# A change to a kernel

A Trainium2 kernel in Tile for eight cores. Each change is traced through the code before it is run; then its result is given, and at the end why.

## The inputs

From the reference program:

~~~python
kernel_name = 'mk_seq_postln_d1_jaxref_r8_63142f'
~~~

The reference program's inputs, by name, type and shape, before any split over the cores:

~~~text
L0_attn_x: bfloat16 [16, 512, 128]
L0_attn_Wq: bfloat16 [128, 128]
L0_attn_bq: bfloat16 [128]
L0_attn_Wk: bfloat16 [128, 128]
L0_attn_bk: bfloat16 [128]
L0_attn_Wv: bfloat16 [128, 128]
L0_attn_bv: bfloat16 [128]
L0_attn_Wo: bfloat16 [128, 128]
L0_attn_bo: bfloat16 [128]
L0_ffn_Wg: bfloat16 [128, 8]
L0_ffn_We: bfloat16 [8, 128, 128]
L0_ffn_be: bfloat16 [8, 128]
~~~

## The kernel

This version passes the check below. Parts that the changes do not touch are left out, as marked.

~~~python
import numpy as np
import ml_dtypes
from collections import deque
from contextlib import ExitStack
import concourse.bass as bass
from concourse import mybir
BF = mybir.dt.bfloat16
F32 = mybir.dt.float32
AF = mybir.ActivationFunctionType
OP = mybir.AluOpType
AX = mybir.AxisListType
ET = mybir.EngineType
bf16 = ml_dtypes.bfloat16
def input_shard_spec():
    return {"L0_attn_x": (("core_a", "core_b", "hbm"), None, None)}
def _consts():
    c = {}
    I = np.eye(128, dtype=np.float32)
    R = np.zeros((128, 128), np.float32)
    for h in range(16):
        for d in range(8):
            if d < 4:
                R[h * 8 + d + 4, h * 8 + d] = -1.0
            else:
                R[h * 8 + d - 4, h * 8 + d] = 1.0
    C = I - 1.0 / 128
    row0 = np.zeros((128, 128), np.float32)
    row0[0] = 1.0
    c["mats"] = np.concatenate([I, R], 1).astype(bf16)
    c["mats2"] = np.concatenate([C, np.zeros((128, 16)), row0], 1).astype(bf16)
    theta = 1250.0 ** (-2.0 * np.arange(4) / 8)
    pos = np.arange(1, 513)
    ang = theta[:, None].astype(np.float32) * pos[None, :].astype(np.float32)
    cos = np.tile(np.cos(ang), (32, 1))
    sin = np.tile(np.sin(ang), (32, 1))
    s = 1 / np.sqrt(8.0)
    cs = np.stack([cos * s, sin * s, cos, sin], 1).astype(bf16)
    c["cs"] = np.stack([cs[:, :, :256], cs[:, :, 256:]], 0)
    km = np.zeros((128, 8), np.float32)
    for p in range(128):
        km[p, p % 64 // 8] = 1
    c["km"] = km
    return c
def kernel(tc, ins, outs):
    nc = tc.nc
    K = _consts()
    x, out = ins["L0_attn_x"], outs[0]
    d_mats = nc.inline_tensor(K["mats"], name="c_mats")
    d_mats2 = nc.inline_tensor(K["mats2"], name="c_mats2")
    d_cs = nc.inline_tensor(K["cs"], name="c_cs")
    d_km = nc.inline_tensor(K["km"], name="c_km")
    W = {k: ins["L0_attn_" + k] for k in ("Wq", "Wk", "Wv", "Wo", "bq", "bk", "bv", "bo")}
    with ExitStack() as es:
        cp = es.enter_context(tc.sbuf_pool(name="const", bufs=1))
# ... lines 55 to 57 left out
        M_BUFS = {"m": 2, "l": 1, "s": 2}
        LO, HI = 1e-30, 1e30
        U = [(0, 0, (0, 1)), (0, 1, (0, 1)), (1, 0, (0, 1)), (1, 1, (0,)), (1, 1, (1,))]
# ... lines 61 to 64 left out
        mats = cp.tile([128, 256], BF, name="mats")
        ident, rotm = mats[:, 0:128], mats[:, 128:256]
        M = cp.tile([128, 272], BF, name="M")
        cen, row0 = M[:, 0:128], M[:, 144:272]
        xsA = cp.tile([128, 4, 2, 128], BF, name="xsA")
        xs = [xsA[:, u] for u in range(4)]
        w_sb = {k: cp.tile([128, 128], BF, name="w" + k) for k in ("Wq", "Wk", "Wv", "Wo")}
        cs = [cp.tile([128, 4, 256], BF, name=f"cs{i}") for i in range(2)]
        km = cp.tile([128, 8], F32, name="km")
        we = cp.tile([128, 8, 128], BF, name="we")
        bcol = {k: cp.tile([128, 1], BF, name="c" + k) for k in ("bq", "bk", "bv", "bo")}
        beS = cp.tile([128, 2, 128], BF, name="beS")
        def ldx(eng, u):
            eng.dma_start(out=xs[u], in_=x[u // 2, (u % 2) * 256:(u % 2) * 256 + 256].rearrange("(t p) d -> p t d", p=128))
        def ldb(eng, k):
            eng.dma_start(out=bcol[k][:], in_=W[k].rearrange("(p o) -> p o", o=1))
        nc.sync.dma_start(out=mats[:], in_=d_mats[:, :])
        nc.scalar.dma_start(out=w_sb["Wq"][:], in_=W["Wq"][:, :])
        ldx(nc.sync, 0)
        nc.scalar.dma_start(out=w_sb["Wk"][:], in_=W["Wk"][:, :])
        ldb(nc.sync, "bq")
        ldb(nc.scalar, "bk")
        nc.scalar.preload_act_table_set("natural_log_exp_and_others")
        nc.sync.dma_start(out=cs[0][:], in_=d_cs[0])
        nc.sync.dma_start(out=km[:], in_=d_km[:, :])
        nc.sync.dma_start(out=w_sb["Wv"][:], in_=W["Wv"][:, :])
        ldx(nc.sync, 1)
        nc.sync.dma_start(out=cs[1][:], in_=d_cs[1])
        ldx(nc.sync, 2)
        ldx(nc.sync, 3)
        nc.sync.dma_start(out=M[:], in_=d_mats2[:, :])
        nc.sync.dma_start(out=M[:, 128:136], in_=ins["L0_ffn_Wg"][:, :])
        nc.sync.dma_start(out=w_sb["Wo"][:], in_=W["Wo"][:, :])
        ldb(nc.sync, "bv")
        ldb(nc.sync, "bo")
        xall = cp.tile([128, 8, 1024], BF, name="xall")
        rsA = cp.tile([128, 8, 16], F32, name="rsA")
        fl = cp.tile([128, 8], F32, name="fl")
        flall = cp.tile([128, 8, 8], F32, name="flall")
        nc.gpsimd.memzero(fl[:])
        va = [cp.tile([128, 2, 16, 9], BF, name=f"va{u}") for u in range(4)]
        kM = [cp.tile([128, 8, 256], BF, name=f"kM{u}") for u in range(4)]
        epsc = cp.tile([128, 2], F32, name="epsc")
        onesm = cp.tile([128, 512], BF, name="onesm")
        nc.vector.memset(onesm[:], 1.0)
        nc.vector.memset(epsc[:, 0:1], 1e-5)
        nc.vector.memset(epsc[:, 1:2], 1e-10)
        nc.gpsimd.memset(va[0][:], 1.0)
        nc.gpsimd.memzero(kM[2][:])
        nc.gpsimd.memset(va[2][:], 1.0)
        nc.gpsimd.memset(va[1][:], 1.0)
        nc.gpsimd.memset(va[3][:], 1.0)
        nc.gpsimd.dma_start(out=we[:], in_=ins["L0_ffn_We"].rearrange("e d h -> d e h"))
        nc.gpsimd.memzero(beS[:])
        for i in range(2):
            nc.gpsimd.dma_start(out=beS[8 * i:8 * i + 8, i, :], in_=ins["L0_ffn_be"][:, :])
        dr = es.enter_context(tc.tile_pool(name="dram", bufs=1, space=bass.MemoryType.DRAM))
        kc = dr.tile([128, 256], BF, name="kc")
        kd = dr.tile([128, 2048], BF, name="kd")
        nc.sync.dma_start(out=kd[:], in_=kM[2][:].rearrange("p h c -> p (h c)"))
        kd_diag = [bass.AP(kd[:].tensor, kd[:].offset + g * 64 * 2048, [[8 * 2048 + 256, 8], [2048, 8], [1, 256]]) for g in range(2)]
        d_disp = [dr.tile([16, 128], BF, name=f"d_disp{i}") for i in range(3)]
        dispB = [cp.tile([128, 16, 128], BF, name=f"dispB{i}") for i in range(3)]
        dpad = [cp.tile([128, 128], BF, name=f"dpad{i}") for i in range(5)]
        for t in dpad:
            nc.gpsimd.memzero(t[:])
        brow = cp.tile([128, 144], BF, name="brow")
        nc.gpsimd.memzero(brow[:])
        wqT = cp.tile([128, 256], BF, name="wqT")
        wkT = cp.tile([128, 256], BF, name="wkT")
        wvT = cp.tile([128, 128], BF, name="wvT")
        woM = cp.tile([128, 144], BF, name="woM")
        brot = cp.tile([128, 2], F32, name="brot")
        bres = cp.tile([128, 1], F32, name="bres")
        xT = [cp.tile([128, 256], BF, name=f"xT{u}") for u in range(4)]
        qT = [cp.tile([128, 256], BF, name=f"qT{u}") for u in range(4)]
        oT = [cp.tile([128, 256], BF, name=f"oT{i}") for i in range(4)]
        res = [cp.tile([128, 2, 128], BF, name=f"res{i}") for i in range(4)]
        every = [cp.tile([128, 8, 256], BF, name=f"every{i}") for i in range(4)]
        def mk(u, slots, kb):
            b, H, qts = U[u]
            qs = [q for q in qts if 2 * H + q >= kb]
            w = 128 * len(qs)
            n = 512 // w
            return [(u, [(8 * f + r, kb, 512 * f + i * w, w) for i, r in enumerate(slots[g:g + n]) for f in range(2)])
                    for g in range(0, len(slots), n)]
        lo, hi = list(range(4)), list(range(4, 8))
        S = []
        for u, hd, kbs in ((0, lo, (0, 1)), (0, hi, (0, 1)), (1, lo, (0, 1)), (2, lo, (0, 1)), (2, hi, (0, 1)),
                           (1, hi, (0, 1)), (1, lo, (2, 3)), (1, hi, (2, 3)),
                           (3, lo, (2, 0, 1)), (3, hi, (2, 0, 1)), (4, lo, (3, 0, 1, 2)), (4, hi, (3, 0, 1, 2))):
            for kb in kbs:
                S += mk(u, hd, kb)
        clk = {"PE": 1.7, "ACT": 0.0, "DVE": 3.0, "SP": 0.0, "Pool": 0.0}
        exps = [0]
        LAT = 0.22
        def free_act(t):
            return exps[0] >= len(S) and max(t, clk["ACT"]) + 1.0 < max(t, clk["DVE"]) + 0.6
        m_live = {"m": [], "l": [], "s": []}
        late = []
        have = {('q', 0), ('k', 0)}
        def mt(shape, dt=F32, nm="m", tag="m"):
            if exps[0] >= len(S) and use_s(tag):
                tag = "s"
            lv = m_live[tag]
            n = M_BUFS[tag]
            assert len(lv) < n or not lv[-n]
            lv.append(True)
            if tag == "s":
                return (tag, len(lv) - 1), ps_s.tile(shape, dt, name=nm, tag="sc")
            return (tag, len(lv) - 1), (ps_m if tag == "m" else ps_l).tile(shape, dt, name=nm, tag=tag)
        m_time = {}
        def tag_time(tag, cnt=1):
            t = 0.0
            lv = m_live[tag]
            for i in range(cnt):
                j = len(lv) + i - M_BUFS[tag]
                if j >= 0:
                    if lv[j]:
                        return None
                    t = max(t, m_time.get((tag, j), 0.0))
            return t
        def use_s(tag):
            a, b = tag_time(tag), tag_time("s")
            return a is None or (b is not None and b < a)
        def mfree(ix):
            m_live[ix[0]][ix[1]] = False
        def wprep(k, dst, n, act, tag="m"):
            ix, p = mt([128, 512], tag=tag)
            nc.tensor.matmul(p[:, :n], w_sb[k][:], mats[:, :n], start=True, stop=True)
            if act:
                nc.scalar.copy(dst[:], p[:, :n])
            else:
                nc.vector.tensor_copy(out=dst[:], in_=p[:, :n])
            mfree(ix)
        def prep_late():
# ... lines 201 to 204 left out
            nc.vector.tensor_copy(out=M[:, 128:136], in_=p[:, :8])
            nc.vector.tensor_tensor(M[:, 136:144], p[:, :8], M[:, 128:136], op=OP.subtract)
            mfree(ix)
            yield "PE", 0.15, 1
# ... lines 209 to 219 left out
            yield "DVE", 0.3, 0
            nc.vector.tensor_copy(out=brow[:1, :144], in_=p[:1, :144])
            nc.vector.tensor_copy(out=bres[:], in_=p[:, 256:257])
            mfree(ix)
            late.append(True)
        def xpose_pe(w):
            ix, p = mt([128, 2, 128], BF, "mt")
            for i in range(2):
                nc.tensor.transpose(p[:, i], xs[w][:, i], ident)
            return ix, p
        def xpose_dve(w, ixp):
            ix, p = ixp
            nc.vector.tensor_copy(out=xT[w][:], in_=p[:].rearrange("a b c -> a (b c)"))
            mfree(ix)
        def rope_mm(w, src):
            ix, p = mt([128, 2, 256])
            for r in range(2):
                nc.tensor.matmul(p[:, r], src[:, r * 128:(r + 1) * 128], xT[w][:], start=True, stop=True)
            return ix, p
        def rope_dve(w, ixp, dst, bk, bi, ci):
            ix, p = ixp
            t = wk.tile([128, 2, 256], BF, name="ropet")
            for r in range(2):
                bias = bcol[bk][:] if r == 0 else brot[:, bi:bi + 1]
                nc.vector.scalar_tensor_tensor(t[:, r], p[:, r], bias, cs[w % 2][:, ci + r], op0=OP.add, op1=OP.mult)
            nc.vector.tensor_add(dst, t[:, 0], t[:, 1])
            mfree(ix)
        kk = [cp.tile([128, 256], BF, name=f"kk{w}") for w in range(4)]
        def mask(w, r):
            nc.vector.tensor_scalar(kM[w][:, r], kk[w][:], km[:, r:r + 1], None, op0=OP.mult)
        def masks(w):
            if w in (1, 3):
                clk["SP"] = max(clk["SP"], clk["DVE"]) + 5.5
                nc.sync.dma_start(out=kc[:], in_=kk[w][:])
                for g in range(2):
                    nc.sync.dma_start(out=kd_diag[g], in_=kc[64 * g:64 * g + 64, :].rearrange("(h j) c -> h j c", j=8))
                nc.sync.dma_start(out=kM[w][:], in_=kd[:].rearrange("p (h c) -> p h c", c=256))
                return
            for r in range(4):
                mask(w, r)
            for h in (4, 12, 5, 13, 6, 14, 7, 15):
                clk["SP"] = max(clk["SP"], clk["DVE"]) + 0.56
                nc.sync.dma_start(out=kM[w][8 * h:8 * h + 8, h % 8], in_=kk[w][8 * h:8 * h + 8, :])
        def v_pe(w):
            ix, p = mt([128, 2, 128])
            for kb in range(2):
                nc.tensor.matmul(p[:, kb], xT[w][:, kb * 128:(kb + 1) * 128], wvT[:], start=True, stop=True)
            return ix, p
        def v_dve(w, ixp):
            ix, p = ixp
            nc.vector.tensor_copy(out=va[w][:, :, :, 0:8], in_=p[:].rearrange("p k (h d) -> p k h d", d=8))
            mfree(ix)
        def proj_x(w):
            yield "PE", 0.14, 1
            a = xpose_pe(w)
            yield "DVE", 0.2, 0
            xpose_dve(w, a)
        def proj_q(w):
            yield "PE", 0.27, 1
            pq = rope_mm(w, wqT)
            yield "DVE", 1.1, 0
            rope_dve(w, pq, qT[w][:], "bq", 0, 0)
            have.add(("q", w))
        def proj_k(w):
            yield "PE", 0.27, 1
            pk = rope_mm(w, wkT)
            yield "DVE", 1.1 + (0.8 if w == 2 else 0), 0
            rope_dve(w, pk, kk[w][:], "bk", 1, 2)
            masks(w)
            have.add(("k", w))
        def proj_v(w):
            yield "PE", 0.14, 1
            a = v_pe(w)
            yield "DVE", 0.33, 0
            v_dve(w, a)
        def proj(w):
            yield from proj_x(w)
            if w == 1:
                yield from proj_q(w)
            else:
                yield from proj_k(w)
                yield from proj_q(w)
                yield from proj_v(w)
        def proj_kv(w):
            yield from proj_k(w)
            yield from proj_v(w)
        def guard():
            mm = cp.tile([128, 2], F32, name="gmm")
            rsv = rsA[:].rearrange("p a h -> p (a h)")
            yield "DVE", 0.5, 0
            nc.vector.reduce_max(mm[:, 0:1], rsv, axis=AX.X)
            nc.vector.tensor_reduce(mm[:, 1:2], rsv, op=OP.min, axis=AX.X)
            nc.gpsimd.tensor_scalar(mm[:, 0:1], mm[:, 0:1], HI, None, op0=OP.is_le)
            nc.gpsimd.tensor_scalar(mm[:, 1:2], mm[:, 1:2], LO, None, op0=OP.is_ge)
            nc.gpsimd.tensor_tensor(fl[:, 0:1], mm[:, 0:1], mm[:, 1:2], op=OP.mult)
            with tc.collective(replica_groups=[list(range(8))], shared_outs=[flall[:]], sems=1) as cc:
                (recv,) = cc.sems
                inc = cc.remote_dma_broadcast_einops(flall[:], fl[:], remote_sem=recv, repeat="R p f -> S p R f")
                cc.wait_inc(recv, inc, acquire=[flall[:]])
            yield "DVE", 0.2, 0, True, clk["DVE"] + 6.5
            flm = cp.tile([128, 1], BF, name="flm")
            nc.vector.tensor_reduce(flm[:], flall[:, :, 0], op=OP.min, axis=AX.X)
            yield "PE", 0.1, 1
            ix, p = mt([1, 1])
# ... lines 324 to 327 left out
        fli = cp.tile([1, 1], mybir.dt.int32, name="fli")
        def post(u, tail=False):
# ... lines 330 to 339 left out
            on = wk.tile([128, 2, 16, 8], BF, name="on")[:, :nt]
# ... lines 341 to 361 left out
        def ffn(xTu, oTu, nt, dp, rs_t, tail=False, j=None):
            B = [128, nt, 8]
            xv = xTu.rearrange("d (p i) -> d i p", i=nt)
            ov = oTu.rearrange("d (p i) -> d i p", i=nt)
            def centre():
                ix, p = mt([128, 512])
                nc.tensor.matmul(p[:, :128 * nt], cen, xv, start=True, stop=False)
                nc.tensor.matmul(p[:, :128 * nt], woM[:, 0:128], ov, start=False, stop=True)
                return ix, p
# ... lines 371 to 381 left out
            lg = sm.tile([128, 2, 8], F32, name="lg")[:, :nt]
            st = sm.tile([128, 2, 6], F32, name="st")[:, :nt]
            mv = sm.tile([128, 2, 2], F32, name="mv")[:, :nt]
# ... lines 385 to 391 left out
            top = sm.tile([128, 2, 8], F32, name="top")[:, :nt]
            for i in range(nt):
                nc.vector.max(top[:, i], lg[:, i])
            e = sm.tile([128, 2, 8], F32, name="e")[:, :nt]
# ... lines 396 to 398 left out
            lnv = sm.tile([128, 2], F32, name="lnv")[:, :nt]
            rstd = sm.tile([128, 2], F32, name="rstd")[:, :nt]
            std = sm.tile([128, 2], F32, name="std")[:, :nt]
            nc.scalar.activation(lnv, mv[:, :, 1], AF.Ln, bias=epsc[:, 0:1])
            nc.scalar.activation(rstd, lnv, AF.Exp, scale=-0.5)
            ee = sm.tile([128, 2, 8], F32, name="ee")[:, :nt]
# ... lines 405 to 413 left out
            rcT = wk.tile([128, 256], BF, name="rcT")
# ... lines 415 to 419 left out
            def we_mm():
                i, eh = blocks.pop(0)
                ix, p = mt([128, 4, 128], tag="s" if tail else "m")
                nc.tensor.matmul(p[:], rcv[:, i], we[:, eh * 4:eh * 4 + 4], start=True, stop=True)
                pend.append((ix, p, i, eh))
# ... lines 425 to 429 left out
            em = sm.tile([128, 2, 8], F32, name="em")[:, :nt]
            den = sm.tile([128, 2], F32, name="den")[:, :nt]
# ... lines 432 to 434 left out
            rden = sm.tile([128, 2], F32, name="rden")[:, :nt]
            nc.vector.reciprocal(rden, den)
            boosts.clear() if j is None else boosts.pop(3 + j, None)
            dT = sm.tile([128, 128], BF, name="dT")
# ... lines 439 to 442 left out
            else:
                disp = sm.tile([128, 2, 8], F32, name="disp")[:, :nt]
            nc.vector.tensor_tensor(disp, em, rden.unsqueeze(2).to_broadcast(B), op=OP.mult)
            nc.vector.tensor_tensor(dp[:, 0:8 * nt].rearrange("p (a b) -> p a b", b=8), disp, std.unsqueeze(2).to_broadcast(B), op=OP.mult)
            if j is not None:
# ... lines 448 to 457 left out
                prod = wk.tile([128, 2, 8, 128], BF, name="prod")
# ... lines 459 to 474 left out
            prod = wk.tile([128, 2, 8, 128], BF, name="prod")
# ... lines 476 to 516 left out
        def ffn_end(nt, ix, acc, mv, rs_t):
            yield "DVE", 0.35 + 0.28 * nt, 0
            st2 = sm.tile([128, 2, 6], F32, name="st2")[:, :nt]
            mv2 = sm.tile([128, 2, 2], F32, name="mv2")[:, :nt]
# ... lines 521 to 524 left out
            vv = sm.tile([128, 2], F32, name="vv")[:, :nt]
            nc.vector.scalar_tensor_tensor(vv, mv[:, :, 1], 1e-5, mv2[:, :, 1], op0=OP.mult, op1=OP.add)
            early = exps[0] < len(S) - 3
            if early:
                cc2 = wk.tile([128, 2, 128], F32, name="cc2")[:, :nt]
                for i in range(nt):
                    nc.vector.tensor_scalar(cc2[:, i], acc[:, i], mv2[:, i, 0:1], None, op0=OP.subtract)
                mfree(ix)
                clk["DVE"] += 0.3 * nt
            yield "ACT", 0.43, 0
            nc.scalar.activation(vv, vv, AF.Ln, bias=epsc[:, 1:2])
            rstd2 = sm.tile([128, 2], F32, name="rstd2")[:, :nt]
            nc.scalar.activation(rstd2, vv, AF.Exp, scale=-0.5)
            yield "DVE", (0.2 if early else 0.32) * nt, 0
            for i in range(nt):
                if early:
                    nc.vector.tensor_scalar(rs_t[:, i], cc2[:, i], rstd2[:, i:i + 1], None, op0=OP.mult)
                else:
                    nc.vector.tensor_scalar(rs_t[:, i], acc[:, i], mv2[:, i, 0:1], rstd2[:, i:i + 1], op0=OP.subtract, op1=OP.mult)
            if not early:
                mfree(ix)
        pts = {}
        blk = {}
        po_t = {}
        done_g = set()
        cnt_u = {u: 16 * len(U[u][2]) for u in range(len(U))}
        def emit_scores(n):
            u, s = S[n]
            b, H, qts = U[u]
            sc = ps_s.tile([128, 1024], F32, name="sc")
            q1 = (qts[-1] + 1) * 128
            for h, kb, c0, w in s:
                half = slice(64 * (h // 8), 64 * (h // 8) + 64)
                nc.tensor.matmul(sc[:, c0:c0 + w], kM[b * 2 + kb // 2][half, h % 8, (kb % 2) * 128:(kb % 2) * 128 + 128],
                                 qT[b * 2 + H][half, q1 - w:q1], start=True, stop=True)
            return sc
        def emit_exp(n, sc):
            u, s = S[n]
            b, H, qts = U[u]
            pt = pp.tile([128, 1024], BF, name="pt")
            nc.scalar.activation(pt[:], sc[:], AF.Exp)
            pts[n] = pt
            kb, w = s[0][1], s[0][3]
            q0 = qts[-1] + 1 - w // 128
            for h, _, c0, _ in s:
                for j in range(w // 128):
                    blk[(u, q0 + j, h, kb)] = (n, c0 + 128 * j)
            if 2 * H + q0 == kb:
                v = pt[:].rearrange("p (c x) -> p c x", x=w)[:, :, 0:128]
                nc.gpsimd.affine_select(out=v, in_=v, pattern=[[0, 1024 // w], [1, 128]], compare_op=OP.is_ge,
                                        fill=0.0, base=0, channel_multiplier=-1)
            out_g = []
            for h, _, _, _ in s:
                for q in qts:
                    if (u, q, h) not in done_g and all((u, q, h, k) in blk for k in range(2 * H + q + 1)):
                        done_g.add((u, q, h))
                        out_g.append((u, q, h))
            return out_g
        def emit_pv(g, pe_end):
            u, q, h = g
            b, H, qts = U[u]
            if u not in po_t:
                po_t[u] = ps_o.tile([128, len(qts), 16, 9], F32, name="po")
            po = po_t[u]
            kbs = sorted(range(2 * H + q + 1), key=lambda k: blk[(u, q, h, k)][0])
            for j, kb in enumerate(kbs):
                n, c0 = blk[(u, q, h, kb)]
                nc.tensor.matmul(po[:, q - qts[0], h, :], pts[n][:, c0:c0 + 128], va[b * 2 + kb // 2][:, kb % 2, h, :],
                                 start=(j == 0), stop=(j == len(kbs) - 1))
# ... lines 594 to 597 left out
        boosts = {}
        po_free = []
        o_done = []
        gens = []
        def add_gen(g, prio, ready, late_gate=False):
            gens.append([prio, ready, next(g), g])
        with tc.manual_schedule(engines={ET.PE, ET.Activation, ET.DVE, ET.SP}):
# ... lines 605 to 612 left out
            ix, p = mt([128, 512], tag="s")
            nc.tensor.matmul(p[:, 0:1], rotm, bcol["bq"][:], start=True, stop=True)
            nc.tensor.matmul(p[:, 1:2], rotm, bcol["bk"][:], start=True, stop=True)
            nc.vector.tensor_copy(out=brot[:], in_=p[:, :2])
            mfree(ix)
            iq, pq = rope_mm(0, wqT)
            pk = rope_mm(0, wkT)
            ix, p = mt([128, 512], tag="l")
# ... lines 621 to 623 left out
            tq = wk.tile([128, 2, 256], BF, name="tq")
            for r in range(2):
                bias = bcol["bq"][:] if r == 0 else brot[:, 0:1]
                nc.scalar.activation(tq[:, r], pq[:, r], AF.Identity, bias=bias)
            mfree(iq)
            rope_dve(0, pk, kk[0][:], "bk", 1, 2)
            nc.vector.tensor_tensor(tq[:], tq[:], cs[0][:, 0:2], op=OP.mult)
            nc.vector.tensor_add(qT[0][:], tq[:, 0], tq[:, 1])
            for r in (0, 1):
                mask(0, r)
            scs = {0: emit_scores(0)}
            for r in (2, 3):
                mask(0, r)
            wprep("Wv", wvT, 128, False)
            scs[1] = emit_scores(1)
            v_dve(0, v_pe(0))
            for r in range(4, 8):
                mask(0, r)
            N = len(S)
            sc_done = {0: 0.0, 1: 0.6}
            exp_end = {}
            nexp, nsc = 0, 2
            pvq = deque()
            pv_ready = {}
            po_time = 0.0
            holder = [None]
# ... lines 650 to 652 left out
            def slot_time(k):
                t = 0.0
                for tag, cnt in (k if isinstance(k, dict) else {"m": k}).items():
                    a = tag_time(tag, cnt)
                    if nexp >= N:
                        b = tag_time("s", cnt)
                        a = b if a is None else a if b is None else min(a, b)
                    if a is None:
                        return None
                    t = max(t, a)
                return t
            while nexp < N or pvq or gens or pending:
                for p_ in list(pending):
                    if p_[0] <= max(clk["ACT"], clk["DVE"]):
                        pending.remove(p_)
                        add_gen(p_[2], p_[1], p_[0])
                if not gens and not pvq and nexp >= N and pending:
                    p_ = pending.pop(0)
                    add_gen(p_[2], p_[1], p_[0])
                cand = []
                sc_t = None
                if nsc < N:
                    u, st_ = S[nsc]
                    need = {("q", U[u][0] * 2 + U[u][1])} | {("k", U[u][0] * 2 + e[1] // 2) for e in st_}
                    if need <= have and nsc - 2 in exp_end:
                        sc_t = max(clk["PE"], exp_end[nsc - 2] + LAT)
                        cand.append((sc_t, exp_end[nsc - 2] - 0.5, "sc", None))
                if nexp < N and nexp in sc_done:
                    cand.append((max(clk["ACT"], sc_done[nexp] + LAT), 2, "exp", None))
                if pvq:
                    g = pvq[0]
                    if g[0] in po_t or not po_t or len(po_free) == len(po_t):
                        t = max(clk["PE"], pv_ready[g] + LAT, po_time + LAT if g[0] not in po_t else 0.0)
                        if True:
                            cand.append((t, pv_ready[g], "pv", None))
                last = None
                for i, (prio, ready, req, g) in sorted(enumerate(gens), key=lambda e: e[1][0] != 1):
                    eng, dur, k = req[:3]
                    if len(req) > 3 and not req[3]:
                        continue
                    if len(req) > 4:
                        ready = max(ready, req[4])
                    t = max(clk[eng], ready)
                    if k:
                        ts = slot_time(k)
                        if ts is None:
                            continue
                        t = max(t, ts + LAT)
                    if prio == 1:
                        last = (eng, t)
                    elif last and last[0] == eng and t < last[1] < t + dur - 0.1:
                        continue
                    if eng == "PE" and sc_t is not None and t + dur > sc_t + 0.25 and t < ready + 0.8:
                        continue
                    boost = 3.0 * (prio <= 1) + boosts.get(prio, 0.0) + 2.0 * (holder[0] is g and m_live["l"][-1])
                    cand.append((t, ready - boost if eng != "ACT" else -1.0, "gen", i))
                if not cand and pending:
                    p_ = pending.pop(0)
                    add_gen(p_[2], p_[1], p_[0])
                    continue
                assert cand, (nsc, nexp, [(g_[0], g_[2]) for g_ in gens], pvq, po_free, list(po_t), have)
                t, _, kind, i = min(cand, key=lambda c: (round(c[0], 2), c[1]))
                if kind == "sc":
                    scs[nsc] = emit_scores(nsc)
                    clk["PE"] = t + 0.3
                    sc_done[nsc] = clk["PE"]
                    nsc += 1
                elif kind == "exp":
                    new = emit_exp(nexp, scs.pop(nexp))
                    clk["ACT"] = t + 0.904
                    exp_end[nexp] = clk["ACT"]
                    u, st_ = S[nexp]
                    kb, w = st_[0][1], st_[0][3]
                    rdy = clk["ACT"]
                    if 2 * U[u][1] + U[u][2][-1] + 1 - w // 128 == kb:
                        clk["Pool"] = max(clk["Pool"], rdy + LAT) + (1.03 if w == 128 else 0.58)
                        rdy = clk["Pool"]
                    for g in new:
                        pvq.append(g)
                        pv_ready[g] = max([rdy] + [pv_ready.get(("b",) + (g[0], g[1], g[2]), 0.0)])
                    for h, _, _, _ in st_:
                        for q in U[u][2]:
                            pv_ready[("b", u, q, h)] = max(rdy, pv_ready.get(("b", u, q, h), 0.0))
                    nexp += 1
                    exps[0] = nexp
# ... lines 738 to 742 left out
                else:
                    prio, ready, req, g = gens[i]
                    eng, dur = req[:2]
                    if eng == "PE" and len(po_free) == len(U):
                        if junk[0] is None:
                            junk[0] = ps_o.tile([128, 512], F32, name="po")
# ... lines 749 to 767 left out
        with tc.If(safe < 128):
# ... lines 769 to 772 left out
            with tc.For_i(0, 16, 1) as bi:
                xb = cp.tile([128, 4, 128], BF, name="s_x")
                nc.sync.dma_start(out=xb[:], in_=xall[:].rearrange("p r (c f) -> p (r c) f", c=2)[:, bass.ds(bi, 1), :].rearrange("p o (t d) -> p (o t) d", d=128))
                xTb = cp.tile([128, 512], BF, name="s_xT")
                qb = cp.tile([128, 512], BF, name="s_q")
                kb_ = cp.tile([128, 512], BF, name="s_k")
                vb = cp.tile([128, 4, 128], BF, name="s_v")
                ob = cp.tile([128, 4, 128], BF, name="s_o")
                oTb = cp.tile([128, 512], BF, name="s_oT")
                kh = cp.tile([128, 512], BF, name="s_kh")
                sb = cp.tile([128, 512], F32, name="s_s")
                pb = cp.tile([128, 512], BF, name="s_p")
                pT = cp.tile([128, 128], BF, name="s_pT")
                tr = cp.tile([128, 2, 256], BF, name="s_t")
                sdp = cp.tile([128, 128], BF, name="s_dp")
                mx = cp.tile([128, 1], F32, name="s_mx")
                sm_ = cp.tile([128, 1], F32, name="s_sm")
                rs_t = [cp.tile([128, 2, 128], BF, name=f"s_r{i}") for i in range(2)]
# ... lines 791 to 796 left out
                for hf in range(2):
                    cols = slice(hf * 256, hf * 256 + 256)
                    for src, dst, bk, bi_, ci in ((wqT, qb, "bq", 0, 0), (wkT, kb_, "bk", 1, 2)):
                        ix, p = mt([128, 2, 256])
                        for r in range(2):
                            nc.tensor.matmul(p[:, r], src[:, r * 128:(r + 1) * 128], xTb[:, cols], start=True, stop=True)
                            bias = bcol[bk][:] if r == 0 else brot[:, bi_:bi_ + 1]
                            nc.vector.scalar_tensor_tensor(tr[:, r], p[:, r], bias, cs[hf][:, ci + r], op0=OP.add, op1=OP.mult)
                        nc.vector.tensor_add(dst[:, cols], tr[:, 0], tr[:, 1])
                        mfree(ix)
                for t in range(4):
                    ix, p = mt([128, 128])
                    nc.tensor.matmul(p[:], xTb[:, t * 128:(t + 1) * 128], wvT[:], start=True, stop=True)
                    nc.vector.tensor_copy(out=vb[:, t], in_=p[:])
                    mfree(ix)
                for h in range(16):
                    nc.vector.tensor_scalar(kh[:], kb_[:], km[:, h % 8:h % 8 + 1], None, op0=OP.mult)
                    half = slice(64 * (h // 8), 64 * (h // 8) + 64)
                    for qt in range(4):
                        n = (qt + 1) * 128
                        ix, p = mt([128, 512])
                        nc.tensor.matmul(p[:, :n], qb[half, qt * 128:n], kh[half, :n], start=True, stop=True)
                        nc.vector.tensor_copy(out=sb[:, :n], in_=p[:, :n])
                        mfree(ix)
                        nc.gpsimd.affine_select(out=sb[:, qt * 128:n], in_=sb[:, qt * 128:n], pattern=[[-1, 128]], compare_op=OP.is_ge,
                                                fill=-1e30, base=0, channel_multiplier=1)
                        nc.vector.reduce_max(mx[:], sb[:, :n], axis=AX.X)
                        nc.vector.tensor_scalar(mx[:], mx[:], -1.0, None, op0=OP.mult)
                        nc.scalar.activation(pb[:, :n], sb[:, :n], AF.Exp, bias=mx[:], accum_out=sm_[:])
                        nc.vector.reciprocal(sm_[:], sm_[:])
                        po_s = ps_o.tile([128, 8], F32, name="po")
                        for t in range(qt + 1):
                            ix, p = mt([128, 128], BF, "mt")
                            nc.tensor.transpose(p[:], pb[:, t * 128:(t + 1) * 128], ident)
                            nc.vector.tensor_copy(out=pT[:], in_=p[:])
                            mfree(ix)
                            nc.tensor.matmul(po_s[:], pT[:], vb[:, t, 8 * h:8 * h + 8], start=(t == 0), stop=(t == qt))
                        nc.vector.tensor_scalar(ob[:, qt, 8 * h:8 * h + 8], po_s[:], sm_[:], None, op0=OP.mult)
                for t in range(4):
                    ix, p = mt([128, 128], BF, "mt")
# ... lines 837 to 839 left out
                for hf in range(2):
                    cols = slice(hf * 256, hf * 256 + 256)
                    for _ in ffn(xTb[:, cols], oTb[:, cols], 2, sdp, rs_t[hf]):
                        pass
                    nc.sync.dma_start(out=out[bass.ds(bi, 1), hf * 256:hf * 256 + 256, :].rearrange("o (p i) d -> p (o i) d", i=2), in_=rs_t[hf][:])
~~~

## The check

Each version is built for the chip and then run in the instruction-level simulator with its race detector on. The run must end, and the outputs must be finite and agree with the reference within bounds. A version can fail by a data race, a semaphore race, a deadlock, NaN or inf, wrong values, a read of memory that it has not written, or a refusal by the build. The simulator fills memory that was never written with NaN and refuses most reads of bytes that still belong to an earlier tile. Tile gives a tile its slot at its first write; tiles of one tag take their slots in the order in which the code first writes them, while other ready work may be reordered; a deadlock over slots is found when the kernel is built.

## Change 1, to the kernel above

~~~diff
--- before.py
+++ after.py
@@ -36,9 +36,9 @@
     s = 1 / np.sqrt(8.0)
     cs = np.stack([cos * s, sin * s, cos, sin], 1).astype(bf16)
     c["cs"] = np.stack([cs[:, :, :256], cs[:, :, 256:]], 0)
-    km = np.zeros((128, 8), np.float32)
+    km = np.zeros((128, 4), np.float32)
     for p in range(128):
-        km[p, p % 64 // 8] = 1
+        km[p, p % 32 // 8] = 1
     c["km"] = km
     return c
 def kernel(tc, ins, outs):
@@ -70,7 +70,7 @@
         xs = [xsA[:, u] for u in range(4)]
         w_sb = {k: cp.tile([128, 128], BF, name="w" + k) for k in ("Wq", "Wk", "Wv", "Wo")}
         cs = [cp.tile([128, 4, 256], BF, name=f"cs{i}") for i in range(2)]
-        km = cp.tile([128, 8], F32, name="km")
+        km = cp.tile([128, 4], F32, name="km")
         we = cp.tile([128, 8, 128], BF, name="we")
         bcol = {k: cp.tile([128, 1], BF, name="c" + k) for k in ("bq", "bk", "bv", "bo")}
         beS = cp.tile([128, 2, 128], BF, name="beS")
@@ -103,33 +103,34 @@
         flall = cp.tile([128, 8, 8], F32, name="flall")
         nc.gpsimd.memzero(fl[:])
         va = [cp.tile([128, 2, 16, 9], BF, name=f"va{u}") for u in range(4)]
-        kM = [cp.tile([128, 8, 256], BF, name=f"kM{u}") for u in range(4)]
+        kM = [cp.tile([128, 4, 256], BF, name=f"kM{u}") for u in range(4)]
+        qM = [cp.tile([128, 4, 256], BF, name=f"qM{u}") for u in range(4)]
         epsc = cp.tile([128, 2], F32, name="epsc")
         onesm = cp.tile([128, 512], BF, name="onesm")
         nc.vector.memset(onesm[:], 1.0)
         nc.vector.memset(epsc[:, 0:1], 1e-5)
         nc.vector.memset(epsc[:, 1:2], 1e-10)
+        nc.gpsimd.memzero(qM[0][:])
         nc.gpsimd.memset(va[0][:], 1.0)
-        nc.gpsimd.memzero(kM[2][:])
-        nc.gpsimd.memset(va[2][:], 1.0)
-        nc.gpsimd.memset(va[1][:], 1.0)
-        nc.gpsimd.memset(va[3][:], 1.0)
-        nc.gpsimd.dma_start(out=we[:], in_=ins["L0_ffn_We"].rearrange("e d h -> d e h"))
-        nc.gpsimd.memzero(beS[:])
-        for i in range(2):
-            nc.gpsimd.dma_start(out=beS[8 * i:8 * i + 8, i, :], in_=ins["L0_ffn_be"][:, :])
         dr = es.enter_context(tc.tile_pool(name="dram", bufs=1, space=bass.MemoryType.DRAM))
-        kc = dr.tile([128, 256], BF, name="kc")
-        kd = dr.tile([128, 2048], BF, name="kd")
-        nc.sync.dma_start(out=kd[:], in_=kM[2][:].rearrange("p h c -> p (h c)"))
-        kd_diag = [bass.AP(kd[:].tensor, kd[:].offset + g * 64 * 2048, [[8 * 2048 + 256, 8], [2048, 8], [1, 256]]) for g in range(2)]
         d_disp = [dr.tile([16, 128], BF, name=f"d_disp{i}") for i in range(3)]
         dispB = [cp.tile([128, 16, 128], BF, name=f"dispB{i}") for i in range(3)]
         dpad = [cp.tile([128, 128], BF, name=f"dpad{i}") for i in range(5)]
-        for t in dpad:
-            nc.gpsimd.memzero(t[:])
         brow = cp.tile([128, 144], BF, name="brow")
-        nc.gpsimd.memzero(brow[:])
+        def pool_setup():
+            nc.gpsimd.memzero(qM[2][:])
+            nc.gpsimd.memzero(qM[1][:])
+            nc.gpsimd.memset(va[2][:], 1.0)
+            nc.gpsimd.memset(va[1][:], 1.0)
+            nc.gpsimd.dma_start(out=we[:], in_=ins["L0_ffn_We"].rearrange("e d h -> d e h"))
+            nc.gpsimd.memzero(brow[:])
+            nc.gpsimd.memzero(beS[:])
+            for i in range(2):
+                nc.gpsimd.dma_start(out=beS[8 * i:8 * i + 8, i, :], in_=ins["L0_ffn_be"][:, :])
+            nc.gpsimd.memzero(qM[3][:])
+            nc.gpsimd.memset(va[3][:], 1.0)
+            for t in dpad:
+                nc.gpsimd.memzero(t[:])
         wqT = cp.tile([128, 256], BF, name="wqT")
         wkT = cp.tile([128, 256], BF, name="wkT")
         wvT = cp.tile([128, 128], BF, name="wvT")
@@ -137,7 +138,6 @@
         brot = cp.tile([128, 2], F32, name="brot")
         bres = cp.tile([128, 1], F32, name="bres")
         xT = [cp.tile([128, 256], BF, name=f"xT{u}") for u in range(4)]
-        qT = [cp.tile([128, 256], BF, name=f"qT{u}") for u in range(4)]
         oT = [cp.tile([128, 256], BF, name=f"oT{i}") for i in range(4)]
         res = [cp.tile([128, 2, 128], BF, name=f"res{i}") for i in range(4)]
         every = [cp.tile([128, 8, 256], BF, name=f"every{i}") for i in range(4)]
@@ -145,10 +145,10 @@
             b, H, qts = U[u]
             qs = [q for q in qts if 2 * H + q >= kb]
             w = 128 * len(qs)
-            n = 512 // w
-            return [(u, [(8 * f + r, kb, 512 * f + i * w, w) for i, r in enumerate(slots[g:g + n]) for f in range(2)])
-                    for g in range(0, len(slots), n)]
-        lo, hi = list(range(4)), list(range(4, 8))
+            n = 256 // w
+            return [(u, [(4 * g + r, kb, (4 * i + g) * w, w) for i, r in enumerate(slots[f:f + n]) for g in range(4)])
+                    for f in range(0, len(slots), n)]
+        lo, hi = [0, 1], [2, 3]
         S = []
         for u, hd, kbs in ((0, lo, (0, 1)), (0, hi, (0, 1)), (1, lo, (0, 1)), (2, lo, (0, 1)), (2, hi, (0, 1)),
                            (1, hi, (0, 1)), (1, lo, (2, 3)), (1, hi, (2, 3)),
@@ -236,30 +236,24 @@
             for r in range(2):
                 nc.tensor.matmul(p[:, r], src[:, r * 128:(r + 1) * 128], xT[w][:], start=True, stop=True)
             return ix, p
+        def split_q(w, a, b_):
+            for g in range(4):
+                rows = slice(32 * g, 32 * g + 32)
+                (nc.gpsimd if w == 0 and g >= 2 else nc.vector).tensor_add(qM[w][rows, g], a[rows], b_[rows])
         def rope_dve(w, ixp, dst, bk, bi, ci):
             ix, p = ixp
             t = wk.tile([128, 2, 256], BF, name="ropet")
             for r in range(2):
                 bias = bcol[bk][:] if r == 0 else brot[:, bi:bi + 1]
                 nc.vector.scalar_tensor_tensor(t[:, r], p[:, r], bias, cs[w % 2][:, ci + r], op0=OP.add, op1=OP.mult)
-            nc.vector.tensor_add(dst, t[:, 0], t[:, 1])
+            if dst is None:
+                split_q(w, t[:, 0], t[:, 1])
+            else:
+                nc.vector.tensor_add(dst, t[:, 0], t[:, 1])
             mfree(ix)
         kk = [cp.tile([128, 256], BF, name=f"kk{w}") for w in range(4)]
         def mask(w, r):
             nc.vector.tensor_scalar(kM[w][:, r], kk[w][:], km[:, r:r + 1], None, op0=OP.mult)
-        def masks(w):
-            if w in (1, 3):
-                clk["SP"] = max(clk["SP"], clk["DVE"]) + 5.5
-                nc.sync.dma_start(out=kc[:], in_=kk[w][:])
-                for g in range(2):
-                    nc.sync.dma_start(out=kd_diag[g], in_=kc[64 * g:64 * g + 64, :].rearrange("(h j) c -> h j c", j=8))
-                nc.sync.dma_start(out=kM[w][:], in_=kd[:].rearrange("p (h c) -> p h c", c=256))
-                return
-            for r in range(4):
-                mask(w, r)
-            for h in (4, 12, 5, 13, 6, 14, 7, 15):
-                clk["SP"] = max(clk["SP"], clk["DVE"]) + 0.56
-                nc.sync.dma_start(out=kM[w][8 * h:8 * h + 8, h % 8], in_=kk[w][8 * h:8 * h + 8, :])
         def v_pe(w):
             ix, p = mt([128, 2, 128])
             for kb in range(2):
@@ -277,15 +271,18 @@
         def proj_q(w):
             yield "PE", 0.27, 1
             pq = rope_mm(w, wqT)
-            yield "DVE", 1.1, 0
-            rope_dve(w, pq, qT[w][:], "bq", 0, 0)
+            yield "DVE", 1.7, 0
+            rope_dve(w, pq, None, "bq", 0, 0)
             have.add(("q", w))
         def proj_k(w):
             yield "PE", 0.27, 1
             pk = rope_mm(w, wkT)
-            yield "DVE", 1.1 + (0.8 if w == 2 else 0), 0
+            yield "DVE", 1.1, 0
             rope_dve(w, pk, kk[w][:], "bk", 1, 2)
-            masks(w)
+            for h in (0, 2):
+                yield "DVE", 0.4, 0
+                mask(w, h)
+                mask(w, h + 1)
             have.add(("k", w))
         def proj_v(w):
             yield "PE", 0.14, 1
@@ -554,9 +551,9 @@
             sc = ps_s.tile([128, 1024], F32, name="sc")
             q1 = (qts[-1] + 1) * 128
             for h, kb, c0, w in s:
-                half = slice(64 * (h // 8), 64 * (h // 8) + 64)
-                nc.tensor.matmul(sc[:, c0:c0 + w], kM[b * 2 + kb // 2][half, h % 8, (kb % 2) * 128:(kb % 2) * 128 + 128],
-                                 qT[b * 2 + H][half, q1 - w:q1], start=True, stop=True)
+                sl = slice(32 * (h // 4), 32 * (h // 4) + 32)
+                nc.tensor.matmul(sc[:, c0:c0 + w], kM[b * 2 + kb // 2][sl, h % 4, (kb % 2) * 128:(kb % 2) * 128 + 128],
+                                 qM[b * 2 + H][sl, h // 4, q1 - w:q1], start=True, stop=True)
             return sc
         def emit_exp(n, sc):
             u, s = S[n]
@@ -627,20 +624,19 @@
                 nc.scalar.activation(tq[:, r], pq[:, r], AF.Identity, bias=bias)
             mfree(iq)
             rope_dve(0, pk, kk[0][:], "bk", 1, 2)
-            nc.vector.tensor_tensor(tq[:], tq[:], cs[0][:, 0:2], op=OP.mult)
-            nc.vector.tensor_add(qT[0][:], tq[:, 0], tq[:, 1])
-            for r in (0, 1):
-                mask(0, r)
+            nc.gpsimd.tensor_tensor(tq[:], tq[:], cs[0][:, 0:2], op=OP.mult)
+            mask(0, 0)
+            split_q(0, tq[:, 0], tq[:, 1])
             scs = {0: emit_scores(0)}
-            for r in (2, 3):
-                mask(0, r)
+            pool_setup()
+            mask(0, 1)
             wprep("Wv", wvT, 128, False)
             scs[1] = emit_scores(1)
             v_dve(0, v_pe(0))
-            for r in range(4, 8):
+            for r in (2, 3):
                 mask(0, r)
             N = len(S)
-            sc_done = {0: 0.0, 1: 0.6}
+            sc_done = {0: 0.0, 1: 0.9}
             exp_end = {}
             nexp, nsc = 0, 2
             pvq = deque()
@@ -714,7 +710,7 @@
                 t, _, kind, i = min(cand, key=lambda c: (round(c[0], 2), c[1]))
                 if kind == "sc":
                     scs[nsc] = emit_scores(nsc)
-                    clk["PE"] = t + 0.3
+                    clk["PE"] = t + 0.54
                     sc_done[nsc] = clk["PE"]
                     nsc += 1
                 elif kind == "exp":
@@ -810,12 +806,12 @@
                     nc.vector.tensor_copy(out=vb[:, t], in_=p[:])
                     mfree(ix)
                 for h in range(16):
-                    nc.vector.tensor_scalar(kh[:], kb_[:], km[:, h % 8:h % 8 + 1], None, op0=OP.mult)
-                    half = slice(64 * (h // 8), 64 * (h // 8) + 64)
+                    nc.vector.tensor_scalar(kh[:], kb_[:], km[:, h % 4:h % 4 + 1], None, op0=OP.mult)
+                    rows = slice(32 * (h // 4), 32 * (h // 4) + 32)
                     for qt in range(4):
                         n = (qt + 1) * 128
                         ix, p = mt([128, 512])
-                        nc.tensor.matmul(p[:, :n], qb[half, qt * 128:n], kh[half, :n], start=True, stop=True)
+                        nc.tensor.matmul(p[:, :n], qb[rows, qt * 128:n], kh[rows, :n], start=True, stop=True)
                         nc.vector.tensor_copy(out=sb[:, :n], in_=p[:, :n])
                         mfree(ix)
                         nc.gpsimd.affine_select(out=sb[:, qt * 128:n], in_=sb[:, qt * 128:n], pattern=[[-1, 128]], compare_op=OP.is_ge,
~~~

### Trace

1. Hunks in order.
 - `_consts`: km becomes [128, 4], one-hot by `p % 32 // 8`. The km tile follows.
 - Tiles: kM goes from 8 to 4 slots, qM [128, 4, 256] x4 is new, and qT, kc, kd and kd_diag go. Pool memsets move into `pool_setup()`.
 - `mk`: `n = 256 // w`, heads `4 * g + r`, columns `(4 * i + g) * w` of the score tile (tag "sc", 1024 fp32); lo/hi become [0, 1] and [2, 3].
 - `split_q` is new, `rope_dve` may call it, and `masks` goes with its SP DMAs. proj_q and proj_k change.
 - `emit_scores`: operands cut to 32 rows, from kM and qM.
 - Prologue: Pool does the cos/sin product, then mask, split_q, scores, pool_setup. Clock constants change.
 - Fallback loop: 32-row slices and `h % 4`.

2. km and kM. Head h owns partitions 8h to 8h+7. For h = 0, p = 0..7 gives column 0. For h = 6, p = 48..55: p % 32 = 16..23, column 2 = 6 % 4. For h = 15, p = 120..127: 24..31, column 3. Group h // 4 gives rows 0, 32 and 96 for these three. Within its 32 rows, kM slot h % 4 therefore keeps head h alone. The index arithmetic is right.

3. Does every kM byte get written before it is read? `mask` writes all 128 partitions of one slot. For w = 0, mask(0,0) precedes emit_scores(0), mask(0,1) precedes emit_scores(1), and slots 2 and 3 come before the loop. S[0] is u = 0, kb = 0, both q tiles, w = 256, n = 1, slot 0: it needs slot 0 only. S[1] is slot 1. S[2] is kb = 1, w = 128, n = 2, slots 0 and 1. For w = 1..3, proj_k masks 0,1 then 2,3 and only then does `have.add(("k", w))`; scores wait on `need <= have`. No early reader is found.

4. qM. `split_q` writes rows 32g..32g+31 of slot g for g = 0..3. emit_scores reads `qM[b * 2 + H][sl, h // 4, ...]` with sl = those same 32 rows and h // 4 = g. The bytes read are exactly the bytes written; the zeroed remainder is never read by this matmul. That is odd: the memzeros only matter to a full 128-row contraction. As to undefined data, nothing is wrong here. The memzero of qM[0] is traced before split_q(0), those of qM[1..3] in pool_setup before the loop's generators run; Tile tracks the overlap.

5. Operand legality. Pool adds in split_q(0) for g = 2, 3 read SBUF tq and write SBUF qM, with no PSUM; the product reads tq and cs, also SBUF. On VectorE both inputs of each add start in the same quadrant, so the two-quadrant hang condition is not met. Pool adds read only partitions written by the same Pool core, and Tile adds waits anyway. For proj_q, g >= 2 with w != 0 goes to VectorE.

6. Moved memsets. va[1..3], brow, beS and dpad are set in pool_setup, traced after emit_scores(0) and before the main loop. va[0] stays early, before v_dve(0). brow is written in prep_late, whose call site is left out, so its order cannot be checked here. Removed DMAs: kd and kc have no other printed reader, and their producers and consumers leave together. Space: kM loses 8 KiB per partition, qM adds 8 KiB, qT loses 2 KiB; no growth.

7. Score layout and exp. With w = 256, c0 = 0, 256, 512, 768. With w = 128, i = 0 gives 0, 128, 256, 384 and i = 1 gives 512 to 896. Each set tiles 1024 columns exactly, and `blk` records the same c0. The diagonal select, on the first 128 of each w, still matches the first query tile. All 16 heads appear over lo and hi. Values would be right if the matmuls were serial.

8. Are the score matmuls serial? Operands start at partition 0, 32, 64 or 96 with K = 32, so each occupies a different row tile of the array. The Trainium skill (TensorE: Matmul & The Clock Gate) says matmuls with distinct row groups run concurrently, starting about 4 ns apart.
 Now the banks: sc is [128, 1024] F32, 4096 bytes per partition, two banks of 512 columns.
 - Before: `c0 = 512 * f + i * w` with f the half. Row tile 0 wrote only the first bank, row tile 64 only the second. No two row tiles shared a bank within a step.
 - After, S[0]: g = 0 writes columns 0..255 and g = 1 writes 256..511, both in the first bank; g = 2 and g = 3 share the second. They are issued back to back.
 - After, S[2] (w = 128, i = 0): g = 0..3 at 0, 128, 256, 384, all four row tiles in the first bank; i = 1 puts all four in the second.
 - The last step (u = 4, w = 128) has the same form.
 Output partitions are all 128, so every quadrant is shared too.

9. Is there anything that orders them? The Trainium skill (PSUM — Partial Sum Buffer) says different row tiles may not access one bank at the same time, that software must synchronise them, and that two TensorE writes from different row tiles of one tiling mode into one bank and quadrant raise PSUM_COLLISION. Disjoint columns do not help. Tile gives two TensorE instructions queue order only, which does not suffice across row tiles. In emit_scores there is no other engine's instruction between the matmuls, and `start=True, stop=True` brings no wait. In-order completion of matmuls does not stop their streams overlapping. The suspicion stands: an unordered pair at the very first emit_scores.

10. Remaining: the fallback loop. `qb[rows, ...]` and `kh[rows, :n]` also use 32-row tiles, but each matmul writes its own `mt` tile, and two live tiles never share a bank. Reuse of a slot waits for the copy out. This closes. The timing constant 0.54 steers emission order.

11. Weighing. Indices, initialisation and legality hold. The fault is in emit_scores: slicing to `sl` makes four row tiles, while `mk` now packs two or four of them into one bank. It occurs on every score step on every schedule, beginning with S[0], where g = 0 and g = 1 both write the first bank. The forecast is a PSUM bank conflict between two unordered TensorE writes, reported as a data race.

Verdict before the run: it fails with a data race (chance of passing: 6 in 100).

### Result

The version failed with a data race.

~~~text
concourse.bass_interp.WorkerRaceCondition: Worker process crashed during simulation: 1 (exit code 1), 2 (exit code 1), 3 (exit code 1), 4 (exit code 1), 5 (exit code 1), 6 (exit code 1), 7 (exit code 1), 8 (exit code 1)
Worker 1 raised bass_rust.PsumBankConflict: PSUM bank conflict (core 0): PE WRITE(sc_265) and the earlier PE WRITE(sc_265) both use PSUM bank 2, partitions 0-31, and nothing orders them: the earlier instruction is PE instruction #42 and engine PE is only synchronized with PE instructions through #30. PSUM collision: two Tensor Engine matmuls from different row tiles (stationary operands at SBUF partitions 0 and 32, tiling mode 32x128) write the same PSUM bank quadrant (partitions 0-127 and 0-127) without ordering. The PE array runs different row tiles of one tiling mode concurrently; on trn2 t [cut]
Prior Instruction I-266 :  PE Matmult wait:S[DVE_88]>=10 out=[dt.float32@sc_265_set:[[1024, 128], [1, 256]]] in=[dt.bfloat16@qM0_166_set:[[1024, 32], [1, 256]], dt.bfloat16@kM0_162_set:[[1024, 32], [1, 128]]] start_tensor_calc=True stop_tensor_calc=True tile_size=(32, 128) tile_position=(0, 0) ldweights=False  update:S[PE_88]++1 layer=timed_kernel
Current Instruction I-267 :  PE Matmult wait:S[DVE_88]>=11 out=[dt.float32@sc_265_set+256:[[1024, 128], [1, 256]]] in=[dt.bfloat16@qM0_166_set+33024:[[1024, 32], [1, 256]], dt.bfloat16@kM0_162_set+32768:[[1024, 32], [1, 128]]] start_tensor_calc=True stop_tensor_calc=True tile_size=(32, 128) tile_position=(32, 0) ldweights=False  update:S[PE_88]++1 layer=timed_kernel
Prior Instruction Traceback:
File "kernel.py", line 630, in kernel
scs = {0: emit_scores(0)}
File "kernel.py", line 555, in emit_scores
nc.tensor.matmul(sc[:, c0:c0 + w], kM[b * 2 + kb // 2][sl, h % 4, (kb % 2) * 128:(kb % 2) * 128 + 128],
~~~

## Trying a fix

Steps 8, 9 and 11 found this fault: I-266 at `tile_position=(0, 0)` and I-267 at `(32, 0)` write columns 0 and 256 of sc_265, both in bank 2. Slice `sl` set it off. The repair must supply one row tile, which zero-padded `qM` permits.

~~~diff
--- before.py
+++ after.py
@@ -552,7 +552,6 @@
             q1 = (qts[-1] + 1) * 128
             for h, kb, c0, w in s:
-                sl = slice(32 * (h // 4), 32 * (h // 4) + 32)
-                nc.tensor.matmul(sc[:, c0:c0 + w], kM[b * 2 + kb // 2][sl, h % 4, (kb % 2) * 128:(kb % 2) * 128 + 128],
-                                 qM[b * 2 + H][sl, h // 4, q1 - w:q1], start=True, stop=True)
+                nc.tensor.matmul(sc[:, c0:c0 + w], kM[b * 2 + kb // 2][:, h % 4, (kb % 2) * 128:(kb % 2) * 128 + 128],
+                                 qM[b * 2 + H][:, h // 4, q1 - w:q1], start=True, stop=True)
             return sc
         def emit_exp(n, sc):
~~~

Every score matmul now uses all 128 rows, so no pair lies in different row tiles and queue order suffices. Slot h // 4 of `qM` is zero outside its 32 rows; there slot h % 4 of `kM` keeps only head h. The new reads cover the zeroed rows: all four `qM` memzeros are traced before their readers, and `mask` writes every partition. No tile grows. A remaining risk is a later race that this first one hid. Chance of passing: 90 in 100.

The patched version gave wrong values.

~~~text
AssertionError: relative error 6.177347e-02 > 2e-2
assert 0.06177346990100126 < 0.02
~~~

### A second try, on top of the first

The run shows the bank conflict gone and a fault behind it. The message only says that relative error 0.0618 exceeds 2e-2, so the cause rests on the code. `emit_pv` reads `va[b * 2 + kb // 2]`, but nothing makes the code write V first: `have` records only "q" and "k", and the pv candidate is guarded by `if True:`. `proj` runs `proj_v` after K and Q, so scores, exp and pv may be emitted first. The matmul then likely reads the 1.0 set by memset: finite, wrong, and no race, since the read precedes the V write in program order. The change likely exposed it through its new durations 1.7, 0.4 and 0.54. The repair tried here is to record V and gate pv on every tile up to `b * 2 + H`, whatever the timing.

~~~diff
--- before.py
+++ after.py
@@ -163,5 +163,5 @@
         m_live = {"m": [], "l": [], "s": []}
         late = []
-        have = {('q', 0), ('k', 0)}
+        have = {('q', 0), ('k', 0), ('v', 0)}
         def mt(shape, dt=F32, nm="m", tag="m"):
             if exps[0] >= len(S) and use_s(tag):
@@ -290,4 +290,5 @@
             yield "DVE", 0.33, 0
             v_dve(w, a)
+            have.add(("v", w))
         def proj(w):
             yield from proj_x(w)
@@ -679,5 +680,5 @@
                     if g[0] in po_t or not po_t or len(po_free) == len(po_t):
                         t = max(clk["PE"], pv_ready[g] + LAT, po_time + LAT if g[0] not in po_t else 0.0)
-                        if True:
+                        if all(("v", U[g[0]][0] * 2 + v_) in have for v_ in range(U[g[0]][1] + 1)):
                             cand.append((t, pv_ready[g], "pv", None))
                 last = None
~~~

A pv group can now be emitted only after `v_dve` has been traced for each V tile it reads; `va[0]` is written before the loop. No tile or space total changes. The new risk is a held pv queue: exps emitted meanwhile take `pt` slots, whose count is in a left-out line, and could deadlock the build. The V generators need only an "m" slot, so the delay should be short. That this order caused the error remains inferred. Chance of passing: 77 in 100.

The patched version passed the check.

The pass bears out both causes, and together the patches cure; nothing was run on a chip. The full contraction without the V gate was the first patched version, which gave wrong values; the gate alone was not tested. No message names the pv matmul that came too early, and the lines that start most generators are left out, so that the new durations exposed the missing gate remains inferred. Row-tile overlap is given up. Two corrections. "The repair must supply one row tile": a bank per row tile would also serve. "`proj` runs `proj_v` after K and Q": not for w = 1, where `proj` yields only `proj_x` and `proj_q`.

## Why change 1 failed

The first rule comes from the message and from the Trainium skill's PSUM page: two different row tiles of one tiling mode may not write one bank and quadrant at the same time, and PE queue order does not keep them apart. Before the change `512 * f` protected these lines, since row tile 0 wrote the first bank and row tile 64 the second. That fault is real on a chip: the page gives error 1004, measured at 4 or more fp32 columns per matmul.

The second fault has another rule. Tile keeps the order in which the code emits conflicting accesses; it does not supply an order that the code emitted wrongly. `va[w]` holds 1.0 from its memset, so a pv matmul emitted before `v_dve(w)` reads valid bytes with the wrong value, and the later write merely waits for it. Neither the race detector nor the NaN fill can see this. In the patched version ("v", w) for w = 1 to 3 enters `have` only after `v_dve`, and pv waits for it; ("v", 0) is there from the start, because `v_dve(0, v_pe(0))` is traced before the loop.

The trace in hindsight. Steps 8 and 9 decided the first fault. Step 7's "Values would be right if the matmuls were serial" is false: the first patch put all score matmuls in one row tile, and the values were still wrong. The step did not ask whether `emit_pv` can be emitted before `v_dve`; step 3 had asked that question of `kM` and found the guard in `have`, which held no entry for V.

Step 5's "Pool adds read only partitions written by the same Pool core" is also false. Cores are counted from the operand's start: in `split_q` the g = 2 add starts at partition 64, so cores 0 and 1 process 64..95, while cores 4 and 5 wrote those rows of `tq` in the product that starts at partition 0. For g = 3 it is cores 0 and 1 against 6 and 7. Only a wait or an explicit drain makes this safe, and the same step rests that on Tile.

Step 6 left the `prep_late` order open. Step 4 rightly saw what the zeros were for.

To carry over. When a change narrows matmul operands to slices of fewer than 128 rows, list for each output bank which row tiles write it with no wait between them; disjoint columns and PE queue order do not protect two different row tiles of one tiling mode in one bank quadrant. When the code picks its own emission order by estimated times, check also, for every operand, that its writer is emitted before the choosing begins or that a condition holds its reader back until the writer is emitted.
